# A change to a kernel

A Trainium2 kernel in Tile. Each change is traced through the code before it is run; then its result is given, and at the end why.

## The inputs

From the reference program:

~~~python
kernel_name = 'mk_adj_preln_d4_adj_64_76e23d'
~~~

The reference program's inputs, by name, type and shape:

~~~text
x: float32 [16, 1024, 64]
adj: float32 [16, 1024, 1024]
nodemask: bool [16, 1024]
L0_gnn_t: float32 []
L0_gnn_W1: float32 [128, 64]
L0_gnn_b1: float32 [64]
L0_gnn_W2: float32 [64, 64]
L0_gnn_b2: float32 [64]
L0_gnn_E1: float32 [128, 64]
L0_gnn_be1: float32 [64]
L0_gnn_E2: float32 [64, 1]
L0_gnn_be2: float32 [1]
L2_gnn_W1: float32 [64, 128]
L2_gnn_b1: float32 [128]
L2_gnn_W2: float32 [128, 64]
L2_gnn_b2: float32 [64]
L3_gnn_W_neighbors: float32 [64, 64]
L3_gnn_W_self: float32 [64, 64]
L3_gnn_bias: float32 [1, 64]
~~~

## The kernel

This version passes the check below. Parts that the changes do not touch are left out, as marked.

~~~python
from contextlib import ExitStack
import concourse.bass as bass
import concourse.tile as tile
from concourse import mybir
from concourse._compat import with_exitstack
F32 = mybir.dt.float32
F16 = mybir.dt.float16
BF = mybir.dt.bfloat16
I32 = mybir.dt.int32
U16 = mybir.dt.uint16
U8 = mybir.dt.uint8
AF = mybir.ActivationFunctionType
ALU = mybir.AluOpType
AX = mybir.AxisListType
P = 128
C = 64
NB = 8
N = 1024
G = 32
L = 32
NCG = 16
NK = 6
NP = 4
T_THRESH = 10.0
F_ID, F_SW, F_ROW, F_LIDX, F_SGN, F_S2, F_RK, F_END = 0, 128, 380, 385, 386, 387, 403, 915
B_SW, B_SW2, B_LB, B_END = 0, 252, 504, 3576
H_ID, H_OFF, H_ONE, H_G, H_PI, H_END = 0, 128, 256, 384, 516, 1028
I16 = mybir.dt.int16
GROUPS = [(0, 1, 38, 17), (1, 1, 20, 15), (2, 2, 18, 12), (4, 2, 16, 10), (6, 2, 13, 1)]
E_ID, E_ONE, E_CAP, E_LOW, E_CN, E_Q, E_END = 0, 128, 256, 264, 272, 280, 320
J_ID, J_BIG, J_OFF, J_ST, J_ROW, J_ONE, J_PI, J_NI, J_END = 0, 128, 256, 384, 896, 1920, 2048, 2176, 2184
PLACES = [22, 20, 18, 17, 16, 14, 13, 12]
PACKS = [(22, 2, 64), (24, 4, 32), (28, 10, 12)]
KB = 4
def _span(cap, low):
    return (low - 1) // 4, -(-3 * (cap - 1) // 4)
def _network(cap, low):
    n = 1
    while n < cap:
# ... lines 40 to 52 left out
    live, kept = set(range(lo, hi + 1)), []
# ... lines 54 to 60 left out
def _patterns(items):
# ... lines 62 to 66 left out
            def run(start, v):
                row = [start]
                while (z := (*x[:2], row[-1][2] + v[0], row[-1][3] + v[1])) in left:
                    row.append(z)
                return row
# ... lines 72 to 85 left out
    return out
def _program(cap, low):
    home, out = [0] * cap, []
    for layer in _network(cap, low):
        for greater in (True, False):
            items = [(home[i], home[j], i, j) for i, j, a, b in layer if (a if greater else b)]
            out += [(greater, p) for p in _patterns(items)]
        for i, j, _, _ in layer:
            home[i] ^= 1
            home[j] ^= 1
    lo, hi = _span(cap, low)
    return out, _patterns([(home[q], 0, q, q - lo) for q in range(lo, hi + 1)])
QT = sum((_span(cap, low)[1] + 1 - _span(cap, low)[0]) * n for _, n, cap, low in GROUPS)
@with_exitstack
def general_path(ctx: ExitStack, tc: tile.TileContext, t: dict, out: bass.AP):
    nc = tc.nc
    x_in, adj, nodemask = t["x"], t["adj"], t["nodemask"]
    B = x_in.shape[0]
    const = ctx.enter_context(tc.tile_pool(name="const", bufs=1))
    loads = ctx.enter_context(tc.tile_pool(name="loads", bufs=3))
    graph = ctx.enter_context(tc.tile_pool(name="graph", bufs=1))
    nodes = ctx.enter_context(tc.tile_pool(name="nodes", bufs=2))
    srt = ctx.enter_context(tc.tile_pool(name="srt", bufs=2))
    wpool = ctx.enter_context(tc.tile_pool(name="wpool", bufs=2))
    work = ctx.enter_context(tc.tile_pool(name="work", bufs=2))
    rows = ctx.enter_context(tc.tile_pool(name="rows", bufs=1))
    psum = ctx.enter_context(tc.tile_pool(name="psum", bufs=1, space=bass.MemoryType.PSUM))
    dram = ctx.enter_context(tc.tile_pool(name="dram", bufs=2, space=bass.MemoryType.DRAM))
    def bank(dt=F32):
        return psum.tile([P, 2048 // mybir.dt.size(dt)], dt, tag="t", name="pt", bufs=2)
    def big(shape, dt):
        return work.tile(shape, dt, tag="big", name="big", bufs=4)
    def mid(shape, dt):
        return work.tile(shape, dt, tag="mid", name="mid", bufs=4)
    cf = const.tile([P, F_END], F32, name="cf")
    nc.sync.dma_start(cf, t["cf"])
    cb = const.tile([P, B_END], BF, name="cb")
    nc.scalar.dma_start(cb, t["cb"])
    ch = const.tile([P, H_END], F16, name="ch")
    nc.scalar.dma_start(ch, t["ch"])
    identf, identh = cf[:, F_ID:F_ID + P], ch[:, H_ID:H_ID + P]
# ... lines 127 to 133 left out
    def swin(table, o):
        return table[:, 124 - o:252 - o]
    sw_f, sw_b, sw_b256 = cf[:, F_SW:F_SW + 252], cb[:, B_SW:B_SW + 252], cb[:, B_SW2:B_SW2 + 252]
    eps = const.tile([P, 1], F32, name="eps")
    nc.vector.memset(eps, 1e-5)
    def weight(name, n):
        w = const.tile([n, t[name].shape[1]], F32, name=name)
        nc.gpsimd.dma_start(w, t[name])
        return w
    def column(name, n):
        w = const.tile([n, 1], F32, name=name)
        nc.gpsimd.dma_start(w, t[name].rearrange("(n o) -> n o", o=1))
        return w
    def along(name, src):
        w = const.tile([P, C], F32, name=name)
        nc.gpsimd.dma_start(w, bass.AP(tensor=src.tensor, offset=src.offset, ap=[[0, P], [1, C]]))
        return w[:, None, :].to_broadcast([P, NB, C])
    w01, w02 = weight("L0_gnn_W1", 2 * C), weight("L0_gnn_W2", C)
    b01, b02 = column("L0_gnn_b1", C), along("b02", t["L0_gnn_b2"])
    w21, w22 = weight("L2_gnn_W1", C), weight("L2_gnn_W2", P)
    b21, b22 = column("L2_gnn_b1", P), along("b22", t["L2_gnn_b2"])
    w3n, w3s = weight("L3_gnn_W_neighbors", C), weight("L3_gnn_W_self", C)
    b3 = along("b3", t["L3_gnn_bias"])
    mask8 = const.tile([B * NB, P], U8, name="mask8")
    nc.gpsimd.dma_start(mask8, nodemask.rearrange("b (i p) -> (b i) p", p=P))
    maskf = const.tile([B * NB, P], F32, name="maskf")
# ... lines 160 to 162 left out
    mask = const.tile([P, B, NB], F32, name="mask")
    nc.vector.tensor_copy(mask.rearrange("p b i -> p (b i)"), pm[:, :B * NB])
    def preln(x):
        ha = nodes.tile([P, NB, C + 1], F32, name="ha")
        s = nodes.tile([P, 4, NB], F32, name="stat")
        xc = mid([P, NB, C], F32)
        sq = mid([P, NB, C], F32)
        nc.vector.tensor_reduce(s[:, 0], x, AX.X, ALU.add)
        nc.vector.tensor_scalar(s[:, 1], s[:, 0], 1.0 / C, None, op0=ALU.mult)
        nc.vector.tensor_tensor(xc, x, s[:, 1, :, None].to_broadcast([P, NB, C]), ALU.subtract)
        nc.scalar.activation(sq, xc, AF.Square)
        nc.vector.tensor_reduce(s[:, 2], sq, AX.X, ALU.add)
        nc.scalar.activation(s[:, 3], s[:, 2], AF.Sqrt, bias=eps, scale=1.0 / C)
        nc.vector.reciprocal(s[:, 2], s[:, 3])
        nc.vector.tensor_tensor(xc, xc, s[:, 2, :, None].to_broadcast([P, NB, C]), ALU.mult)
        nc.vector.tensor_scalar(ha[:, :, :C], xc, 0.0, None, op0=ALU.max)
        nc.gpsimd.memset(ha[:, :, C:], 1.0)
        return ha
    def transposed(h, dst):
        for q in range(2):
            p = bank()
            for u in range(4):
                nc.tensor.transpose(p[:C, u * P:(u + 1) * P], h[:, 4 * q + u, :C], identf)
            nc.scalar.copy(dst[:, q * 512:(q + 1) * 512], p[:C, :])
    def messages(h, adjt, dst, p0):
        for q in range(2):
            p = bank()
            for j in range(NB):
                nc.tensor.matmul(p[p0:p0 + C, :], h[:, j, :C], adjt[:, j, q * 512:(q + 1) * 512],
                                 start=j == 0, stop=j == NB - 1)
            nc.scalar.copy(dst[:, q * 512:(q + 1) * 512], p[p0:p0 + C, :])
    def per_node(p, lhs, w):
        for i in range(NB):
            nc.tensor.matmul(p[:, i * C:(i + 1) * C], lhs[:, i * P:(i + 1) * P], w, start=True, stop=True)
        return p.rearrange("p (i c) -> p i c", c=C)
    def load_graph(b):
        adjt = graph.tile([P, NB, N], F32, name="adjt")
        validt = graph.tile([P, NB, N], F16, name="validt")
        rems = [work.tile([P, NB // 2, N], U8, tag="cd", name="rem") for _ in range(2)]
        for i in range(NB):
            a = loads.tile([P, N], F32, name="a")
# ... lines 204 to 218 left out
            si = nodes.tile([P, 2], I32, name="si")
            nc.vector.tensor_scalar(si[:, 0:1], cum[:, N - 1:N], 1.0, None, op0=ALU.add)
            nc.vector.tensor_scalar(si[:, 1:2], si[:, 0:1], 1, None, op0=ALU.arith_shift_right)
            sf = nodes.tile([P, 4], F32, name="sf")
# ... lines 223 to 241 left out
        deg = graph.tile([P, 3, NB], F32, name="deg")
# ... lines 243 to 248 left out
        return adjt, validt, deg[:, 2]
    def layer0(x, adjt):
        ha = preln(x)
        zt = big([P, N], F32)
        transposed(ha, zt[:C])
        messages(ha, adjt, zt[C:], C)
        th = big([C, N], F32)
# ... lines 256 to 259 left out
        dh = per_node(bank(), th, w02)
        nc.vector.tensor_tensor(x, x, b02, ALU.add)
        nc.vector.tensor_tensor(x, x, dh, ALU.add)
    def layer1(x, adjt):
        ha = preln(x)
        den = nodes.tile([P, NB], F32, name="den")
# ... lines 266 to 285 left out
    def network(key, pay):
        def exchange(a, b, lo, hi, pa, pb, plo, phi, shape):
# ... lines 288 to 292 left out
            m = srt.tile([P, 512], F16, name="sm", bufs=1)
            d = srt.tile([P, 512], F16, name="sd", bufs=1)
# ... lines 295 to 303 left out
        def fresh():
            return (srt.tile([P, 512], F32, name="sk"),
                    None if pay is None else srt.tile([P, 512], F16, name="sp"))
        def step(size, mirror):
            nonlocal key, pay
            h = size // 2
            k2, p2 = fresh()
            def halves(v):
                if v is None:
                    return None, None
                v = v.rearrange("p (u v) -> p u v", v=size)
                return v[:, :, :h], (v[:, :, size - 1:h - 1:-1] if mirror else v[:, :, h:])
            (a, b), (lo, hi), (pa, pb), (plo, phi) = map(halves, (key, k2, pay, p2))
            exchange(a, b, lo, hi, pa, pb, plo, phi, (512 // size, h))
            key, pay = k2, p2
# ... lines 319 to 343 left out
    def rank_nodes(ha):
        key = srt.tile([P, 512], F32, name="sk")
# ... lines 346 to 360 left out
        scratch = dram.tile([G, C, L], F32, name="scratch")
# ... lines 362 to 364 left out
        split = srt.tile([P, 3, NCG, L], BF, name="split", bufs=1)
# ... lines 366 to 369 left out
        key = srt.tile([P, 512], F32, name="sk")
# ... lines 371 to 385 left out
        buk = srt.tile([P, NB, NCG, 4], F16, name="buk", bufs=1)
        bits = srt.tile([P, NP, NB, NCG, 4], F16, name="bits", bufs=1)
# ... lines 388 to 398 left out
    def positions(validt):
        kb = rows.tile([P, NK, N], F16, name="kb")
        kr = rows.tile([P, 512], F16, name="kr")
        coef = rows.tile([P, 512], F32, name="coef")
# ... lines 403 to 422 left out
    def bucket_weights(cg, buk, bits):
        bk = buk[:, :, cg, None, :]
        oh = wpool.tile([P, NB, G + 1, 4], BF, name="oh")
        nc.vector.tensor_tensor(oh, bk.to_broadcast([P, NB, G + 1, 4]),
                                iota_g[:, None].to_broadcast([P, NB, G + 1, 4]), ALU.is_equal)
        below = wpool.tile([P, NB, G, 4], BF, name="below")
        nc.vector.tensor_tensor(below, bk.to_broadcast([P, NB, G, 4]),
                                iota_g[:, None, 1:].to_broadcast([P, NB, G, 4]), ALU.is_lt)
        edge = wpool.tile([P, NB, G, 4], BF, name="edge", bufs=1)
        nc.vector.tensor_tensor(edge, oh[:, :, 1:], oh[:, :, :G], ALU.subtract)
        pieces = [wpool.tile([P, NB, G, 4], BF, name="piece", bufs=5) for _ in range(NP)]
# ... lines 434 to 438 left out
    def ts(o, a, s0, op0, s1=None, op1=None):
        if op1 is None:
            nc.vector.tensor_scalar(o, a, s0, None, op0=op0)
        else:
            nc.vector.tensor_scalar(o, a, s0, s1, op0=op0, op1=op1)
    SHR, AND = ALU.logical_shift_right, ALU.bitwise_and
    def bit_counts(w):
        c1, c2, c4, u = (rows.tile([P, 512], U16, name=n) for n in ("c1", "c2", "c4", "tmp"))
        tt = nc.vector.tensor_tensor
        ts(u, w, 1, SHR, 0x5555, AND)
        tt(c1, w, u, ALU.subtract)
        ts(u, c1, 2, SHR, 0x3333, AND)
        ts(c2, c1, 0x3333, AND)
        tt(c2, c2, u, ALU.add)
        ts(u, c2, 4, SHR)
        tt(c4, c2, u, ALU.add)
        ts(c4, c4, 0x0F0F, AND)
        return c1, c2, c4, u
    def select_bit(w0, w1, r):
        tt = nc.vector.tensor_tensor
        m, s, v = (rows.tile([P, 512], U16, name=n) for n in ("m", "s", "v"))
        def descend(n, first=False):
            tt(m, r, v, ALU.is_ge)
            tt(v, v, m, ALU.mult)
            tt(r, r, v, ALU.subtract)
            if first:
                ts(s, m, float(n), ALU.mult)
            else:
                ts(v, m, float(n), ALU.mult)
                tt(s, s, v, ALU.add)
# ... lines 469 to 475 left out
        top = rows.tile([P, 512], U16, name="top")
# ... lines 477 to 485 left out
        place = rows.tile([P, 512], BF, name="place", bufs=2)
        tt(place, s, top, ALU.add)
        return place
    def quantiles(ha, validt, split, buk, bits, kb, kr, coef):
        res = nodes.tile([P, NB, C], F32, name="res", bufs=1)
        for cgp in range(NCG // 2):
            acc = [psum.tile([P, 512], F32, name=n) for n in ("cu", "h0", "h1")]
            below_k = []
            for tl in range(4):
# ... lines 495 to 497 left out
                cd = work.tile([P, 2 + NP, 512], F16, name="cd")
                for i, w in enumerate(weights):
                    p = psum.tile([P, 512], F32, name="pg", bufs=2)
# ... lines 501 to 508 left out
                for k in range(NK):
                    pr = work.tile([P, 1 + NP, 512], BF, name="pr")
# ... lines 511 to 518 left out
            w0, w1, r = (rows.tile([P, 512], U16, name=n) for n in ("w0", "w1", "r"))
# ... lines 520 to 523 left out
            val = psum.tile([P, 512], F32, name="val")
            for tl in range(4):
                g, h = divmod(tl, 2)
                cg = 2 * cgp + g
                if h == 0:
                    tab = work.tile([P, 3, L, 4], BF, name="tab")
# ... lines 530 to 553 left out
            def part(v, h):
                v = v[:, 4 * h:4 * h + 4, :C].rearrange("p f (c g) -> p f g c", g=NCG)
                return v[:, :, 2 * cgp:2 * cgp + 2, :]
# ... lines 557 to 559 left out
    def layer2(b, x, validt):
        ha = preln(x)
        split, buk, bits = rank_nodes(ha)
        res = quantiles(ha, validt, split, buk, bits, *positions(validt))
        rt = big([P, N], F32)
        transposed(res, rt[:C])
        h1 = big([P, N], F32)
# ... lines 567 to 574 left out
        nc.vector.tensor_tensor(x, x, o[:, 0], ALU.add)
    def layer3(x, adjt, inv_deg):
        ha = preln(x)
        ht = big([P, N], F32)
        transposed(ha, ht[:C])
        mt = big([C, N], F32)
        messages(ha, adjt, mt, 0)
        o = big([P, 2, NB, C], F32)
        zn = per_node(bank(), mt, w3n)
        nc.vector.tensor_tensor(o[:, 0], zn, inv_deg[:, :, None].to_broadcast([P, NB, C]), ALU.mult)
        zs = per_node(bank(), ht[:C], w3s)
# ... lines 586 to 588 left out
    for b in range(B):
        x = nodes.tile([P, NB, C], F32, name="x")
        nc.gpsimd.dma_start(x, x_in[b].rearrange("(i p) c -> p i c", p=P))
        adjt, validt, inv_deg = load_graph(b)
# ... lines 593 to 598 left out
def direct_path(ctx: ExitStack, tc: tile.TileContext, t: dict, out: bass.AP, flag):
    nc = tc.nc
    x_in, adj, nodemask = t["x"], t["adj"], t["nodemask"]
    B = x_in.shape[0]
    const = ctx.enter_context(tc.tile_pool(name="const", bufs=1))
    loads = ctx.enter_context(tc.tile_pool(name="loads", bufs=2))
    graph = ctx.enter_context(tc.tile_pool(name="graph", bufs=1))
    nodes = ctx.enter_context(tc.tile_pool(name="nodes", bufs=2))
    lists = ctx.enter_context(tc.tile_pool(name="lists", bufs=2))
    work = ctx.enter_context(tc.tile_pool(name="work", bufs=2))
    raws = ctx.enter_context(tc.tile_pool(name="raws", bufs=1))
    psum = ctx.enter_context(tc.tile_pool(name="psum", bufs=1, space=bass.MemoryType.PSUM))
    dram = ctx.enter_context(tc.tile_pool(name="dram", bufs=2, space=bass.MemoryType.DRAM))
    tt, ts, act = nc.vector.tensor_tensor, nc.vector.tensor_scalar, nc.scalar.activation
    cf = const.tile([P, E_END], F32, name="ef")
    nc.sync.dma_start(cf, t["ef"])
    ch = const.tile([P, J_END], F16, name="eh")
    nc.scalar.dma_start(ch, t["eh"])
    identf, onesf = cf[:, E_ID:E_ID + P], cf[:, E_ONE:E_ONE + P]
# ... lines 618 to 622 left out
    eps = const.tile([P, 1], F32, name="eps")
    nc.vector.memset(eps, 1e-5)
    zero = const.tile([1, C], F32, name="zero")
    nc.vector.memset(zero, 0.0)
    bad = const.tile([P, NB], F32, name="bad")
    nc.vector.memset(bad, 0.0)
    def weight(name, n):
        w = const.tile([n, t[name].shape[1]], F32, name=name)
        nc.gpsimd.dma_start(w, t[name])
        return w
    def column(name, n):
        w = const.tile([n, 1], F32, name=name)
        nc.gpsimd.dma_start(w, t[name].rearrange("(n o) -> n o", o=1))
        return w
    def along(name, src):
        w = const.tile([P, C], F32, name=name)
        nc.gpsimd.dma_start(w, bass.AP(tensor=src.tensor, offset=src.offset, ap=[[0, P], [1, C]]))
        return w[:, None, :].to_broadcast([P, NB, C])
    w01, w02 = weight("L0_gnn_W1", 2 * C), weight("L0_gnn_W2", C)
    b01, b02 = column("L0_gnn_b1", C), along("b02", t["L0_gnn_b2"])
    w21, w22 = weight("L2_gnn_W1", C), weight("L2_gnn_W2", P)
    b21, b22 = column("L2_gnn_b1", P), along("b22", t["L2_gnn_b2"])
    w3n, w3s = weight("L3_gnn_W_neighbors", C), weight("L3_gnn_W_self", C)
    b3 = along("b3", t["L3_gnn_bias"])
    mask8 = lists.tile([B * NB, P], U8, tag="ab", name="mask8")
    nc.gpsimd.dma_start(mask8, nodemask.rearrange("b (i p) -> (b i) p", p=P))
    maskf = lists.tile([B * NB, P], F32, tag="ab", name="maskf")
    nc.vector.tensor_copy(maskf, mask8)
    pm = psum.tile([P, 512], F32, tag="t", name="pt", bufs=3)
    nc.tensor.transpose(pm[:, :B * NB], maskf, identf[:B * NB, :B * NB])
    mask = const.tile([P, B, NB], F32, name="mask")
# ... lines 654 to 656 left out
    clk = Clock()
    def after(dve=0.0, pe=0.0, act=0.0, lat=0.3):
        clk.dve += dve
        at = clk.dve
        if pe:
            clk.pe = at = max(clk.pe, at) + pe
        if act:
            clk.act = at = max(clk.act, at) + act
        return at + lat
    def bank(dt=F32):
        return psum.tile([P, 2048 // mybir.dt.size(dt)], dt, tag="t", name="pt", bufs=3)
    def bank2():
        return psum.tile([P, N], F32, tag="t2", name="pt2", bufs=2)
    def big(u, shape):
        return work.tile(shape, F32, tag=f"big{u}", name="big", bufs=2)
    def mid(u, shape):
        return work.tile(shape, F32, tag=f"mid{u}", name="mid", bufs=2)
    def preln(u, x, ha):
        s = nodes.tile([P, 4, NB], F32, name="stat")
        xc = mid(u, [P, NB, C])
        sq = mid(u, [P, NB, C])
        nc.vector.tensor_reduce(s[:, 0], x, AX.X, ALU.add)
        ts(s[:, 1], s[:, 0], 1.0 / C, None, op0=ALU.mult)
        tt(xc, x, s[:, 1, :, None].to_broadcast([P, NB, C]), ALU.subtract)
        act(sq, xc, AF.Square)
        yield after(1.5, act=0.65)
        nc.vector.tensor_reduce(s[:, 2], sq, AX.X, ALU.add)
        act(s[:, 3], s[:, 2], AF.Sqrt, bias=eps, scale=1.0 / C)
        yield after(0.7, act=1.0)
        nc.vector.reciprocal(s[:, 2], s[:, 3])
        tt(xc, xc, s[:, 2, :, None].to_broadcast([P, NB, C]), ALU.mult)
        act(ha[:, :, :C], xc, AF.Relu)
        yield after(0.9, act=0.65)
    def transposed(h, dst):
        for q in range(2):
            p = bank()
            for u in range(4):
                nc.tensor.transpose(p[:C, u * P:(u + 1) * P], h[:, 4 * q + u, :C], identf)
            nc.scalar.copy(dst[:, q * 512:(q + 1) * 512], p[:C, :])
        clk.pe = max(clk.pe, clk.dve) + 3
        clk.act = max(clk.act, clk.pe) + 1.2
    def messages(h, adjt, dst, p0, n=C):
        p = bank2()
        for j in range(NB):
            for q in range(2):
                s = slice(q * 512, (q + 1) * 512)
                nc.tensor.matmul(p[p0:p0 + n, s], h[:, j, :n], adjt[:, j, s], start=j == 0, stop=j == NB - 1)
        nc.scalar.copy(dst, p[p0:p0 + n, :])
    def per_node(p, lhs, w):
        for i in range(NB):
            nc.tensor.matmul(p[:, i * C:(i + 1) * C], lhs[:, i * P:(i + 1) * P], w, start=True, stop=True)
        return p.rearrange("p (i c) -> p i c", c=C)
    state = [dict() for _ in range(B)]
    done = set()
    queued = []
    def load_rows(k):
        if k < B * NB:
            a = loads.tile([P, N], F32, name="a", bufs=3)
            nc.sync.dma_start(a, adj[k // NB, k % NB * P:(k % NB + 1) * P, :])
            queued.append(a)
    def adjacency(b):
        g = state[b]
        adjt = graph.tile([P, NB, N], F32, name="adjt")
        nb = graph.tile([P, NB, N], F16, name="nb")
        mn = nodes.tile([P, 3, NB], F32, name="mn")
        for i in range(NB):
# ... lines 723 to 726 left out
            for q in range(2):
                p = bank()
                for u in range(4):
                    j = 4 * q + u
                    nc.tensor.transpose(p[:, u * P:(u + 1) * P], a[:, j * P:(j + 1) * P], identf)
                nc.scalar.copy(adjt[:, 4 * q:4 * q + 4, i * P:(i + 1) * P],
                               p.rearrange("p (u m) -> p u m", m=P))
            load_rows(NB * b + i + 3)
# ... lines 735 to 738 left out
        g.update(adjt=adjt, at=clk.act)
        done.add(("rows", b))
        si = nodes.tile([P, 2, NB], I32, name="si")
        sf = nodes.tile([P, 4, NB], F32, name="sf")
# ... lines 743 to 752 left out
        gone = graph.tile([P, NB, N], F16, name="gone")
        def flipped(i):
            nbt = lists.tile([P, NB, P], F16, name="nbt")
            p = bank(F16)
            for j in range(NB):
                nc.tensor.transpose(p[:, j * P:(j + 1) * P], nb[:, i, j * P:(j + 1) * P], identh)
            nc.scalar.copy(nbt, p.rearrange("p (j m) -> p j m", m=P))
            return nbt
        nbt = flipped(0)
        waiting = None
        for i in range(NB):
            following = flipped(i + 1) if i + 1 < NB else None
            p = bank2()
            for j in range(NB):
                o, e = j * P, (j // 4 + 1) * 512
                nc.tensor.matmul(p[:, o:e], nbt[:, j, :], stair[:, :e - o], start=j % 4 == 0, stop=j % 4 == 3)
            ab = lists.tile([P, N], F16, name="ab")
            for q in range(2):
                s = slice(q * 512, (q + 1) * 512)
                act(ab[:, s], p[:, s], AF.Abs, bias=sf[:, 2 + q, i:i + 1], scale=2.0)
            nbt = following
            ready = after(0, pe=3.7, act=2.4)
            if waiting:
                yield waiting[2]
                ts(gone[:, waiting[0], :], waiting[1], sf[:, 1, waiting[0]:waiting[0] + 1], -1.0,
                   op0=ALU.is_equal, op1=ALU.mult)
                clk.dve += 0.5
            waiting = (i, ab, ready)
        yield waiting[2]
        ts(gone[:, waiting[0], :], waiting[1], sf[:, 1, waiting[0]:waiting[0] + 1], -1.0,
           op0=ALU.is_equal, op1=ALU.mult)
        clk.dve += 0.5
        keys_d = dram.tile([N, N], F16, name="keys_d")
        ms = nodes.tile([P, NB], F32, name="ms")
        for i in range(NB):
            p = bank2()
            for q in range(2):
# ... lines 790 to 797 left out
                if i // 4 == q:
                    nc.tensor.matmul(p[:, i * P:(i + 1) * P], identh, big_i, start=False, stop=True)
            act(nb[:, i, :], p, AF.Relu)
            nc.sync.dma_start(keys_d[i * P:(i + 1) * P], nb[:, i, :])
            act(p, p, AF.Sign, accum_out=ms[:, i:i + 1])
            yield after(0, pe=4.5, act=2.3) - 4.0
        mv = nodes.tile([P, NB], F32, name="mv")
        act(mv, ms, AF.Copy, bias=512.0, scale=0.5)
        yield clk.act + 0.3
        key = nodes.tile([P, NB], F32, name="key")
        nc.vector.scalar_tensor_tensor(key, ms, 512.0, cn8, op0=ALU.mult, op1=ALU.add)
        neg = nodes.tile([P, NB], F32, name="neg")
        ts(neg, key, -1.0, None, op0=ALU.mult)
        p = bank2()
        for q in range(2):
            spread = lists.tile([P, 4, P], F32, tag="ab", name="spread")
            tt(spread, identf[:, None, :].to_broadcast([P, 4, P]),
               key[:, 4 * q:4 * q + 4, None].to_broadcast([P, 4, P]), ALU.mult)
            nc.tensor.matmul(p[:, q * 512:(q + 1) * 512], onesf, spread.rearrange("p j m -> p (j m)"),
                             start=True, stop=True)
        over = nodes.tile([P, NB], F32, name="over")
        for i in range(NB):
            sink = lists.tile([P, N], F16, tag="ab", name="sink")
            act(sink, p, AF.Sign, bias=neg[:, i:i + 1], accum_out=over[:, i:i + 1])
        yield after(1.6, pe=1.3, act=10.5)
        pos = nodes.tile([P, NB], I32, name="pos", bufs=5)
        ts(pos, over, 0.5, 511.5, op0=ALU.mult, op1=ALU.add)
        pi = nodes.tile([P, 2, NB], I32, name="pi")
        ts(pi[:, 0], pos, P - 1, None, op0=ALU.bitwise_and)
        ts(pi[:, 1], pos, 7, None, op0=ALU.arith_shift_right)
        ph = nodes.tile([P, 2, NB], F16, name="ph")
        nc.vector.tensor_copy(ph, pi)
        low = lists.tile([P, NB, P], F16, tag="ab", name="low")
        tt(low, pidx[:, None, :].to_broadcast([P, NB, P]), ph[:, 0, :, None].to_broadcast([P, NB, P]), ALU.is_equal)
        high = nodes.tile([P, NB, NB], F16, name="high")
        tt(high, pidx[:, None, :NB].to_broadcast([P, NB, NB]), ph[:, 1, :, None].to_broadcast([P, NB, NB]),
           ALU.is_equal)
        both = nodes.tile([P, 2, NB, NB], F16, name="both")
# ... lines 836 to 841 left out
        m = nodes.tile([P, NB], F32, name="m", bufs=3)
        nc.scalar.copy(m, p[:, NB:2 * NB])
        yield after(2.3, pe=1.2, act=0.2) - 0.2
        node = nodes.tile([P, NB], I32, name="node", bufs=3)
# ... lines 846 to 849 left out
    def neighbour_lists(b):
        g = state[b]
        ks = []
        def load_keys(i):
            if i < NB:
                k = lists.tile([P, N], F16, name="k", bufs=KB)
                nc.gpsimd.indirect_dma_start(k, None, g["keys_d"],
                                             bass.IndirectOffsetOnAxis(ap=g["node"][:, i:i + 1], axis=0))
                clk.pool = max(clk.pool, clk.dve) + 1.3
                ks.append((k, clk.pool + 3.5))
# ... lines 860 to 862 left out
        found = lists.tile([P, total], F32, name="found", bufs=1)
        m = g["m"]
        o = 0
        for b0, n, cap, _ in GROUPS:
            for i in range(b0, b0 + n):
# ... lines 868 to 873 left out
                for r in range(1, -(-cap // 8)):
# ... lines 875 to 880 left out
                    most = nodes.tile([P, 8], U16, name="most")
# ... lines 882 to 888 left out
        index = lists.tile([P, total], I32, name="index")
        ts(index, found, -1.0, float(N), op0=ALU.mult, op1=ALU.add)
        pack_d = dram.tile([len(PACKS), P], I32, name="pack_d")
        pack = nodes.tile([P, len(PACKS)], I32, name="pack")
# ... lines 893 to 896 left out
        s = nodes.tile([P, 2, NB], F32, name="s")
# ... lines 898 to 901 left out
        at = nodes.tile([P, 3, NB], F32, name="at")
        for k in range(3):
            ts(at[:, k], m, (k + 1) / 4, -(k + 1) / 4, op0=ALU.mult, op1=ALU.add)
        far = lists.tile([P, 3, QT], F32, name="far", bufs=1)
        o = 0
        for b0, n, cap, low in GROUPS:
# ... lines 908 to 917 left out
        done.add(("index", b))
        yield after(1.7, act=1.7)
        wts = lists.tile([P, QT], F32, name="wts", bufs=3)
        tt(wts, far[:, 0], far[:, 2], ALU.add)
        tt(wts, wts, far[:, 1], ALU.add)
        clk.dve += 0.4
        g.update(wts=wts)
        done.add(("lists", b))
    def layers(b):
        g = state[b]
        adjt = g["adjt"]
        x = nodes.tile([P, NB, C], F32, name="x", bufs=3)
        nc.sync.dma_start(x, x_in[b].rearrange("(i p) c -> p i c", p=P))
        yield max(g["at"], clk.dve + 3)
        ha = nodes.tile([P, NB, C + 1], F32, name="ha")
        yield from preln(0, x, ha)
        zt = big(0, [P, N])
        transposed(ha, zt[:C])
        messages(ha, adjt, zt[C:], C)
        tt(x, x, b02, ALU.add)
        yield after(0.7, pe=10.5, act=1.1)
        th = big(0, [C, N])
        for q in range(2):
            p = bank()
            nc.tensor.matmul(p[:C, :], w01, zt[:, q * 512:(q + 1) * 512], start=True, stop=True)
            act(th[:, q * 512:(q + 1) * 512], p[:C, :], AF.Tanh, bias=b01)
        dh = per_node(bank(), th, w02)
        yield after(0, pe=1.3, act=2.8) + 2.8
        tt(x, x, dh, ALU.add)
        clk.dve += 0.7
        ha = nodes.tile([P, NB, C + 1], F32, name="ha")
# ... lines 949 to 955 left out
        adjt_d = dram.tile([NB, P, N], F32, name="adjt_d", bufs=5)
        deg = nodes.tile([P, 3, NB], F32, name="deg", bufs=5)
        for j in range(NB):
            act(adjt[:, j], adjt[:, j], AF.Copy, accum_out=deg[:, 0, j:j + 1])
            nc.sync.dma_start(adjt_d[j], adjt[:, j])
        done.add(("adjt", b))
        yield after(0, pe=10.5, act=1.1) + 2.5
        clk.act += 10
        den = nodes.tile([P, NB, 1], F32, name="den")
# ... lines 965 to 972 left out
        ha = nodes.tile([P, NB, C + 1], F32, name="h2", bufs=3)
# ... lines 974 to 983 left out
    def gathers(b):
        g = state[b]
        yield max(g["rows_at"], clk.pool)
        for k, (b0, n, cap, _) in enumerate(GROUPS):
            while not (b == 0 or ("sort", b - 1, k) in done):
                yield None
            raw = raws.tile([P, cap, n * C], F32, name=f"raw{k}")
# ... lines 991 to 997 left out
            if k == 0:
                packed = nodes.tile([P, len(PACKS) * C], F32, name="packed", bufs=1)
# ... lines 1000 to 1003 left out
                rows_d = dram.tile([len(PACKS), P, C], F32, name="rows_d")
# ... lines 1005 to 1024 left out
    def sum_set(dims):
        offsets = [0]
        for c, d, _ in dims:
            offsets = [o + d * k for o in offsets for k in range(c)]
        return offsets
    def view(v, first, dims, w):
        a = v[:, first, :]
        ap = [a.ap[0], *[[s * w, c] for c, s in dims if c > 1], [1, w]]
        if len(ap) > 2 and ap[-2][0] == w:
            ap[-2:] = [[1, w * ap[-2][1]]]
        return bass.AP(tensor=a.tensor, offset=a.offset, ap=ap)
    def sorts(b):
        g = state[b]
        agg_d = dram.tile([N, C], F32, name="agg_d")
        agg = nodes.tile([P, NB, C], F32, name="agg", bufs=1)
        for k, (b0, n, cap, low) in enumerate(GROUPS):
# ... lines 1041 to 1045 left out
            other = work.tile([P, cap, w], F32, tag="other", name="other", bufs=1)
# ... lines 1047 to 1066 left out
            half = nodes.tile([P, C], F32, name="half")
            sums = [agg[:, b0 + ii] for ii in range(n)] if n == 2 else [agg[:, b0], half]
            for e, (s, i, j) in enumerate(places):
                for ii in range(n):
# ... lines 1071 to 1087 left out
    def tail(b):
        g = state[b]
        x, ha, adjt_d = g["x"], g["h2"], g["adjt_d"]
        yield g["agg_at"]
        res = nodes.tile([P, NB, C], F32, name="res", bufs=1)
# ... lines 1093 to 1095 left out
        clk.pool = max(clk.pool, clk.dve) + 10.5
# ... lines 1097 to 1099 left out
        rt = big(1, [C, N])
        transposed(res, rt)
        h1 = big(1, [P, N])
        for q in range(2):
            p = bank()
            nc.tensor.matmul(p, w21, rt[:, q * 512:(q + 1) * 512], start=True, stop=True)
            act(h1[:, q * 512:(q + 1) * 512], p, AF.Relu, bias=b21)
        y = per_node(bank(), h1, w22)
        yield after(0, pe=2.2, act=1.5) + 3.2
        o = mid(1, [P, NB, C])
        tt(o, y, b22, ALU.add)
# ... lines 1111 to 1113 left out
        ats = []
        def load_part(k):
            if k < 2 * NB:
                a = loads.tile([P, 512], F32, name="at", bufs=3)
                nc.sync.dma_start(a, adjt_d[k % NB][:, k // NB * 512:(k // NB + 1) * 512])
                ats.append(a)
        for k in range(3):
            load_part(k)
        ha = nodes.tile([P, NB, C + 1], F32, name="ha")
        yield from preln(1, x, ha)
        ht = big(1, [C, N])
        transposed(ha, ht)
        zs = per_node(bank(), ht, w3s)
        tt(x, x, b3, ALU.add)
        yield after(0.7, pe=3, lat=0.5)
        tt(x, x, zs, ALU.add)
        clk.dve += 0.7
        mt = big(1, [C, N])
        for q in range(2):
            p = psum.tile([P, 512], F32, name="tm")
            for j in range(NB):
                k = NB * q + j
                nc.tensor.matmul(p[:C, :], ha[:, j, :C], ats[k], start=j == 0, stop=j == NB - 1)
                load_part(k + 3)
                clk.pe = max(clk.pe, clk.dve) + 0.65
                if j < NB - 1:
                    yield clk.dve + 2.0
            nc.scalar.copy(mt[:, q * 512:(q + 1) * 512], p[:C, :])
            yield after(0, act=0.6) + 0.1
        zn = per_node(bank(), mt, w3n)
        yield after(0, pe=2.6)
        o = mid(1, [P, NB, C])
        tt(o, zn, g["inv_deg"][:, :, None].to_broadcast([P, NB, C]), ALU.mult)
# ... lines 1147 to 1152 left out
    wcol = const.tile([P, 3], F32, name="wcol")
    for k, w in enumerate((0.25, 0.5, 0.25)):
        nc.vector.memset(wcol[:, k:k + 1], w)
    zcol = const.tile([P, 1], F32, name="zcol")
    nc.vector.memset(zcol, 0.0)
    programs = [_program(cap, low) for _, _, cap, low in GROUPS]
    h_ds = [dram.tile([N + 1, C], F32, name=f"h_d{k}", bufs=1) for k in range(3)]
    for h_d in h_ds:
        nc.gpsimd.dma_start(h_d[N:N + 1], zero)
    def over_graphs(step, *needs):
        for b in range(B):
            while any(b >= back and (what, b - back) not in done for what, back in needs):
                yield None
            yield from step(b)
# ... lines 1167 to 1174 left out
    for k in range(3):
        load_rows(k)
    with tc.manual_schedule():
        ready = [0.0] * len(streams)
# ... lines 1179 to 1194 left out
    one = nodes.tile([P, 1], F32, name="one")
# ... lines 1196 to 1200 left out
def kernel_body(ctx: ExitStack, tc: tile.TileContext, t: dict, out: bass.AP):
    nc = tc.nc
    pool = ctx.enter_context(tc.tile_pool(name="flag", bufs=1))
    flag = pool.tile([1, 1], I32, name="flag")
    direct_path(tc, t, out, flag)
    many = nc.values_load(flag[:1, :1], min_val=0, max_val=P)
    with tc.If(many > 0):
        general_path(tc, t, out)
# ... lines 1209 to 1214 left out
    for b0, n, cap, low in GROUPS:
# ... lines 1216 to 1272 left out
_INS = ['x', 'adj', 'nodemask', 'L0_gnn_W1', 'L0_gnn_b1', 'L0_gnn_W2', 'L0_gnn_b2', 'L2_gnn_W1', 'L2_gnn_b1',
        'L2_gnn_W2', 'L2_gnn_b2', 'L3_gnn_W_neighbors', 'L3_gnn_W_self', 'L3_gnn_bias']
def kernel(**inputs):
# ... lines 1276 to 1285 left out
    for name, a in given.items():
        arrays[f"in_{name}_dram"] = a
        t[name] = nc.dram_tensor(f"in_{name}_dram", a.shape, _mybir.dt.from_np(a.dtype), kind="ExternalInput").ap()
    out = nc.dram_tensor("out_0_dram", given["x"].shape, _mybir.dt.float32, kind="ExternalOutput").ap()
# ... lines 1290 to 1294 left out
~~~

## The check

Each version is built for the chip and then run in the instruction-level simulator with its race detector on. The run must end, and the outputs must be finite and agree with the reference within bounds. A version can fail by a data race, a semaphore race, a deadlock, NaN or inf, wrong values, a read of memory that it has not written, or a refusal by the build. The simulator fills memory that was never written with NaN and refuses most reads of bytes that still belong to an earlier tile. Tile gives a tile its slot at its first write; tiles of one tag take their slots in the order in which the code first writes them, while other ready work may be reordered; a deadlock over slots is found when the kernel is built. The race detector takes semaphore waits and drains, with what follows from them, as order. Queue order serves between TensorE's matmuls and transposes, except in the row-tile case below; on another engine it does not order a compute instruction's write after an earlier compute instruction's read, whatever the distance. It also counts as data races, when nothing orders them, two engines on one PSUM bank and 32-partition quadrant, reads included; two matmuls from different row tiles of one tiling mode into one bank and quadrant; and two Pool instructions in which different Q7 cores both read or both write the same 16 partitions, the cores being counted from each operand's start partition. A wait on an engine's compute instruction covers its earlier compute instructions. Most reads of SBUF or PSUM bytes last written under another tensor's name are refused, padding included.

## Change 1, to the kernel above

~~~diff
--- before.py
+++ after.py
@@ -622,31 +622,37 @@
     jrow, onerow = ch[0:1, J_ROW:J_ROW + N], ch[0:1, J_ONE:J_ONE + P]
     eps = const.tile([P, 1], F32, name="eps")
     nc.vector.memset(eps, 1e-5)
-    zero = const.tile([1, C], F32, name="zero")
-    nc.vector.memset(zero, 0.0)
     bad = const.tile([P, NB], F32, name="bad")
     nc.vector.memset(bad, 0.0)
     def weight(name, n):
         w = const.tile([n, t[name].shape[1]], F32, name=name)
         nc.gpsimd.dma_start(w, t[name])
         return w
-    def column(name, n):
-        w = const.tile([n, 1], F32, name=name)
-        nc.gpsimd.dma_start(w, t[name].rearrange("(n o) -> n o", o=1))
+    def column(name, n, twice=1):
+        w = const.tile([twice * n, 1], F32, name=name)
+        for u in range(twice):
+            nc.gpsimd.dma_start(w[u * n:(u + 1) * n], t[name].rearrange("(n o) -> n o", o=1))
+        return w
+    def both_halves(name, apart=0):
+        w = const.tile([P, t[name].shape[1] + apart], F32, name=name)
+        if apart:
+            nc.vector.memset(w, 0.0)
+        for u in range(2):
+            nc.gpsimd.dma_start(w[u * C:(u + 1) * C, u * apart:u * apart + t[name].shape[1]], t[name])
         return w
     def along(name, src):
         w = const.tile([P, C], F32, name=name)
         nc.gpsimd.dma_start(w, bass.AP(tensor=src.tensor, offset=src.offset, ap=[[0, P], [1, C]]))
         return w[:, None, :].to_broadcast([P, NB, C])
-    w01, w02 = weight("L0_gnn_W1", 2 * C), weight("L0_gnn_W2", C)
-    b01, b02 = column("L0_gnn_b1", C), along("b02", t["L0_gnn_b2"])
-    w21, w22 = weight("L2_gnn_W1", C), weight("L2_gnn_W2", P)
+    w01, w02 = weight("L0_gnn_W1", 2 * C), both_halves("L0_gnn_W2", C)
+    b01, b02 = column("L0_gnn_b1", C, 2), along("b02", t["L0_gnn_b2"])
+    w21, w22 = both_halves("L2_gnn_W1"), weight("L2_gnn_W2", P)
     b21, b22 = column("L2_gnn_b1", P), along("b22", t["L2_gnn_b2"])
-    w3n, w3s = weight("L3_gnn_W_neighbors", C), weight("L3_gnn_W_self", C)
+    w3n, w3s = both_halves("L3_gnn_W_neighbors", C), both_halves("L3_gnn_W_self", C)
     b3 = along("b3", t["L3_gnn_bias"])
-    mask8 = lists.tile([B * NB, P], U8, tag="ab", name="mask8")
+    mask8 = lists.tile([B * NB, P], U8, tag="nbt", name="mask8")
     nc.gpsimd.dma_start(mask8, nodemask.rearrange("b (i p) -> (b i) p", p=P))
-    maskf = lists.tile([B * NB, P], F32, tag="ab", name="maskf")
+    maskf = lists.tile([B * NB, P], F32, tag="ab", name="maskf", bufs=1)
     nc.vector.tensor_copy(maskf, mask8)
     pm = psum.tile([P, 512], F32, tag="t", name="pt", bufs=3)
     nc.tensor.transpose(pm[:, :B * NB], maskf, identf[:B * NB, :B * NB])
@@ -668,7 +674,7 @@
     def bank2():
         return psum.tile([P, N], F32, tag="t2", name="pt2", bufs=2)
     def big(u, shape):
-        return work.tile(shape, F32, tag=f"big{u}", name="big", bufs=2)
+        return work.tile(shape, F32, tag=f"big{u}", name="big", bufs=1)
     def mid(u, shape):
         return work.tile(shape, F32, tag=f"mid{u}", name="mid", bufs=2)
     def preln(u, x, ha):
@@ -702,18 +708,28 @@
                 s = slice(q * 512, (q + 1) * 512)
                 nc.tensor.matmul(p[p0:p0 + n, s], h[:, j, :n], adjt[:, j, s], start=j == 0, stop=j == NB - 1)
         nc.scalar.copy(dst, p[p0:p0 + n, :])
-    def per_node(p, lhs, w):
-        for i in range(NB):
-            nc.tensor.matmul(p[:, i * C:(i + 1) * C], lhs[:, i * P:(i + 1) * P], w, start=True, stop=True)
+    def paired(h, dst):
+        p = bank()
+        for q in range(4):
+            nc.tensor.transpose(p[:, q * P:(q + 1) * P], h[:, 2 * q:2 * q + 2, :].rearrange("p u c -> p (u c)"), identf)
+        nc.scalar.copy(dst, p)
+        clk.pe = max(clk.pe, clk.dve) + 1.5
+        clk.act = max(clk.act, clk.pe) + 0.7
+    def per_node(p, lhs, w, n):
+        o = NB // n * C
+        for i in range(n):
+            nc.tensor.matmul(p[:, i * o:(i + 1) * o], lhs[:, i * P:(i + 1) * P], w, start=True, stop=True)
         return p.rearrange("p (i c) -> p i c", c=C)
+    def even(v, u):
+        return v.rearrange("c (q u p) -> c u q p", u=2, p=P)[:, u]
     state = [dict() for _ in range(B)]
     done = set()
     queued = []
     def load_rows(k):
-        if k < B * NB:
-            a = loads.tile([P, N], F32, name="a", bufs=3)
-            nc.sync.dma_start(a, adj[k // NB, k % NB * P:(k % NB + 1) * P, :])
-            queued.append(a)
+        if k < B * NB // 2:
+            a = loads.tile([P, 2, N], F32, name="a", bufs=2)
+            nc.sync.dma_start(a, adj[k // 4, k % 4 * 2 * P:(k % 4 + 1) * 2 * P, :].rearrange("(u p) n -> p u n", p=P))
+            queued.extend((a[:, 0], a[:, 1]))
     def adjacency(b):
         g = state[b]
         adjt = graph.tile([P, NB, N], F32, name="adjt")
@@ -731,7 +747,8 @@
                     nc.tensor.transpose(p[:, u * P:(u + 1) * P], a[:, j * P:(j + 1) * P], identf)
                 nc.scalar.copy(adjt[:, 4 * q:4 * q + 4, i * P:(i + 1) * P],
                                p.rearrange("p (u m) -> p u m", m=P))
-            load_rows(NB * b + i + 3)
+            if i % 2:
+                load_rows((NB * b + i) // 2 + 2)
             for q in range(2):
                 s = slice(q * 512, (q + 1) * 512)
                 act(nb[:, i, s], nb[:, i, s], AF.Copy, accum_out=mn[:, q, i:i + 1])
@@ -766,20 +783,19 @@
             for j in range(NB):
                 o, e = j * P, (j // 4 + 1) * 512
                 nc.tensor.matmul(p[:, o:e], nbt[:, j, :], stair[:, :e - o], start=j % 4 == 0, stop=j % 4 == 3)
-            ab = lists.tile([P, N], F16, name="ab")
             for q in range(2):
                 s = slice(q * 512, (q + 1) * 512)
-                act(ab[:, s], p[:, s], AF.Abs, bias=sf[:, 2 + q, i:i + 1], scale=2.0)
+                act(gone[:, i, s], p[:, s], AF.Abs, bias=sf[:, 2 + q, i:i + 1], scale=2.0)
             nbt = following
             ready = after(0, pe=3.7, act=2.4)
             if waiting:
-                yield waiting[2]
-                ts(gone[:, waiting[0], :], waiting[1], sf[:, 1, waiting[0]:waiting[0] + 1], -1.0,
+                yield waiting[1]
+                ts(gone[:, waiting[0], :], gone[:, waiting[0], :], sf[:, 1, waiting[0]:waiting[0] + 1], -1.0,
                    op0=ALU.is_equal, op1=ALU.mult)
                 clk.dve += 0.5
-            waiting = (i, ab, ready)
-        yield waiting[2]
-        ts(gone[:, waiting[0], :], waiting[1], sf[:, 1, waiting[0]:waiting[0] + 1], -1.0,
+            waiting = (i, ready)
+        yield waiting[1]
+        ts(gone[:, waiting[0], :], gone[:, waiting[0], :], sf[:, 1, waiting[0]:waiting[0] + 1], -1.0,
            op0=ALU.is_equal, op1=ALU.mult)
         clk.dve += 0.5
         keys_d = dram.tile([N, N], F16, name="keys_d")
@@ -798,7 +814,8 @@
                 if i // 4 == q:
                     nc.tensor.matmul(p[:, i * P:(i + 1) * P], identh, big_i, start=False, stop=True)
             act(nb[:, i, :], p, AF.Relu)
-            nc.sync.dma_start(keys_d[i * P:(i + 1) * P], nb[:, i, :])
+            if i % 2:
+                nc.sync.dma_start(keys_d[(i - 1) * P:(i + 1) * P].rearrange("(u p) n -> p u n", p=P), nb[:, i - 1:i + 1])
             act(p, p, AF.Sign, accum_out=ms[:, i:i + 1])
             yield after(0, pe=4.5, act=2.3) - 4.0
         mv = nodes.tile([P, NB], F32, name="mv")
@@ -810,14 +827,14 @@
         ts(neg, key, -1.0, None, op0=ALU.mult)
         p = bank2()
         for q in range(2):
-            spread = lists.tile([P, 4, P], F32, tag="ab", name="spread")
+            spread = lists.tile([P, 4, P], F32, tag="ab", name="spread", bufs=1)
             tt(spread, identf[:, None, :].to_broadcast([P, 4, P]),
                key[:, 4 * q:4 * q + 4, None].to_broadcast([P, 4, P]), ALU.mult)
             nc.tensor.matmul(p[:, q * 512:(q + 1) * 512], onesf, spread.rearrange("p j m -> p (j m)"),
                              start=True, stop=True)
         over = nodes.tile([P, NB], F32, name="over")
         for i in range(NB):
-            sink = lists.tile([P, N], F16, tag="ab", name="sink")
+            sink = lists.tile([P, N], F16, tag="ab", name="sink", bufs=1)
             act(sink, p, AF.Sign, bias=neg[:, i:i + 1], accum_out=over[:, i:i + 1])
         yield after(1.6, pe=1.3, act=10.5)
         pos = nodes.tile([P, NB], I32, name="pos", bufs=5)
@@ -827,7 +844,7 @@
         ts(pi[:, 1], pos, 7, None, op0=ALU.arith_shift_right)
         ph = nodes.tile([P, 2, NB], F16, name="ph")
         nc.vector.tensor_copy(ph, pi)
-        low = lists.tile([P, NB, P], F16, tag="ab", name="low")
+        low = lists.tile([P, NB, P], F16, tag="ab", name="low", bufs=1)
         tt(low, pidx[:, None, :].to_broadcast([P, NB, P]), ph[:, 0, :, None].to_broadcast([P, NB, P]), ALU.is_equal)
         high = nodes.tile([P, NB, NB], F16, name="high")
         tt(high, pidx[:, None, :NB].to_broadcast([P, NB, NB]), ph[:, 1, :, None].to_broadcast([P, NB, NB]),
@@ -917,7 +934,7 @@
         g.update(index=index, pack=pack)
         done.add(("index", b))
         yield after(1.7, act=1.7)
-        wts = lists.tile([P, QT], F32, name="wts", bufs=3)
+        wts = lists.tile([P, QT], F32, name="wts", bufs=2)
         tt(wts, far[:, 0], far[:, 2], ALU.add)
         tt(wts, wts, far[:, 1], ALU.add)
         clk.dve += 0.4
@@ -936,13 +953,13 @@
         messages(ha, adjt, zt[C:], C)
         tt(x, x, b02, ALU.add)
         yield after(0.7, pe=10.5, act=1.1)
-        th = big(0, [C, N])
+        th = mid(0, [P, 512])
+        p = bank()
         for q in range(2):
-            p = bank()
-            nc.tensor.matmul(p[:C, :], w01, zt[:, q * 512:(q + 1) * 512], start=True, stop=True)
-            act(th[:, q * 512:(q + 1) * 512], p[:C, :], AF.Tanh, bias=b01)
-        dh = per_node(bank(), th, w02)
-        yield after(0, pe=1.3, act=2.8) + 2.8
+            nc.tensor.matmul(p[q * C:(q + 1) * C, :], w01, even(zt, q), start=True, stop=True)
+        act(th, p, AF.Tanh, bias=b01)
+        dh = per_node(bank(), th, w02, 4)
+        yield after(0, pe=1.3, act=2.1) + 2.8
         tt(x, x, dh, ALU.add)
         clk.dve += 0.7
         ha = nodes.tile([P, NB, C + 1], F32, name="ha")
@@ -957,7 +974,8 @@
         deg = nodes.tile([P, 3, NB], F32, name="deg", bufs=5)
         for j in range(NB):
             act(adjt[:, j], adjt[:, j], AF.Copy, accum_out=deg[:, 0, j:j + 1])
-            nc.sync.dma_start(adjt_d[j], adjt[:, j])
+            if j % 2:
+                nc.sync.dma_start(adjt_d[j - 1:j + 1].rearrange("u p n -> p u n"), adjt[:, j - 1:j + 1])
         done.add(("adjt", b))
         yield after(0, pe=10.5, act=1.1) + 2.5
         clk.act += 10
@@ -1064,7 +1082,7 @@
             places = []
             for (s, _, i, j), dims in result:
                 places += [(s, i + u, j + u) for u in sum_set(dims)]
-            half = nodes.tile([P, C], F32, name="half")
+            half = nodes.tile([P, C], F32, name="half", bufs=1)
             sums = [agg[:, b0 + ii] for ii in range(n)] if n == 2 else [agg[:, b0], half]
             for e, (s, i, j) in enumerate(places):
                 for ii in range(n):
@@ -1097,14 +1115,14 @@
         yield clk.pool + 3.5
         tt(res, res, ha[:, :, :C], ALU.add)
         clk.dve += 0.7
-        rt = big(1, [C, N])
-        transposed(res, rt)
+        rt = mid(1, [P, 512])
+        paired(res, rt)
         h1 = big(1, [P, N])
-        for q in range(2):
+        for u in range(2):
             p = bank()
-            nc.tensor.matmul(p, w21, rt[:, q * 512:(q + 1) * 512], start=True, stop=True)
-            act(h1[:, q * 512:(q + 1) * 512], p, AF.Relu, bias=b21)
-        y = per_node(bank(), h1, w22)
+            nc.tensor.matmul(p, w21[u * C:(u + 1) * C], rt[u * C:(u + 1) * C], start=True, stop=True)
+            act(even(h1, u), p.rearrange("p (q m) -> p q m", m=P), AF.Relu, bias=b21)
+        y = per_node(bank(), h1, w22, 8)
         yield after(0, pe=2.2, act=1.5) + 3.2
         o = mid(1, [P, NB, C])
         tt(o, y, b22, ALU.add)
@@ -1113,34 +1131,34 @@
         clk.dve += 2.1
         ats = []
         def load_part(k):
-            if k < 2 * NB:
-                a = loads.tile([P, 512], F32, name="at", bufs=3)
-                nc.sync.dma_start(a, adjt_d[k % NB][:, k // NB * 512:(k // NB + 1) * 512])
+            if k < NB:
+                a = loads.tile([P, N], F32, name="at", bufs=3)
+                nc.sync.dma_start(a, adjt_d[k])
                 ats.append(a)
         for k in range(3):
             load_part(k)
-        ha = nodes.tile([P, NB, C + 1], F32, name="ha")
+        ha = nodes.tile([P, NB, C], F32, name="ha")
         yield from preln(1, x, ha)
-        ht = big(1, [C, N])
-        transposed(ha, ht)
-        zs = per_node(bank(), ht, w3s)
+        ht = mid(1, [P, 512])
+        paired(ha, ht)
+        zs = per_node(bank(), ht, w3s, 4)
         tt(x, x, b3, ALU.add)
         yield after(0.7, pe=3, lat=0.5)
         tt(x, x, zs, ALU.add)
         clk.dve += 0.7
-        mt = big(1, [C, N])
-        for q in range(2):
-            p = psum.tile([P, 512], F32, name="tm")
-            for j in range(NB):
-                k = NB * q + j
-                nc.tensor.matmul(p[:C, :], ha[:, j, :C], ats[k], start=j == 0, stop=j == NB - 1)
-                load_part(k + 3)
-                clk.pe = max(clk.pe, clk.dve) + 0.65
-                if j < NB - 1:
-                    yield clk.dve + 2.0
-            nc.scalar.copy(mt[:, q * 512:(q + 1) * 512], p[:C, :])
-            yield after(0, act=0.6) + 0.1
-        zn = per_node(bank(), mt, w3n)
+        p = psum.tile([P, 512], F32, name="tm")
+        for j in range(NB):
+            for q in range(2):
+                nc.tensor.matmul(p[q * C:(q + 1) * C, :], ha[:, j, :], even(ats[j], q),
+                                 start=j == 0, stop=j == NB - 1)
+            load_part(j + 3)
+            clk.pe = max(clk.pe, clk.dve) + 1.3
+            if j < NB - 1:
+                yield clk.dve + 4.0
+        mt = mid(1, [P, 512])
+        nc.scalar.copy(mt, p)
+        yield after(0, act=0.6) + 0.1
+        zn = per_node(bank(), mt, w3n, 4)
         yield after(0, pe=2.6)
         o = mid(1, [P, NB, C])
         tt(o, zn, g["inv_deg"][:, :, None].to_broadcast([P, NB, C]), ALU.mult)
@@ -1158,7 +1176,7 @@
     programs = [_program(cap, low) for _, _, cap, low in GROUPS]
     h_ds = [dram.tile([N + 1, C], F32, name=f"h_d{k}", bufs=1) for k in range(3)]
     for h_d in h_ds:
-        nc.gpsimd.dma_start(h_d[N:N + 1], zero)
+        nc.gpsimd.dma_start(h_d[N:N + 1], w02[:1, C:])
     def over_graphs(step, *needs):
         for b in range(B):
             while any(b >= back and (what, b - back) not in done for what, back in needs):
@@ -1172,7 +1190,7 @@
         over_graphs(neighbour_lists, ("keys", 0), ("gathers", 2), ("sorts", 3)),
         over_graphs(sorts, ("lists", 0)),
     ]
-    for k in range(3):
+    for k in range(2):
         load_rows(k)
     with tc.manual_schedule():
         ready = [0.0] * len(streams)
~~~

### Trace

1. The hunks, in order.
 - `zero` goes. `column` gets `twice`. `both_halves` is new. `w02`, `w3n`, `w3s` become [128,128], `w21` becomes [128,128] and `b01` becomes [128,1].
 - `mask8` moves to tag "nbt", and `maskf` takes "ab" with bufs=1.
 - `big` drops to bufs=1.
 - `paired` and `even` are new, and `per_node` takes `n`.
 - `load_rows` moves pairs [P,2,N] with bufs=2.
 - `ab` goes, and `gone` takes the Abs result in place.
 - `keys_d` and `adjt_d` are written two blocks per DMA.
 - `spread`, `sink` and `low` get bufs=1, `wts` 2 and `half` 1.
 - Layer 0's `th`, and the tail's `rt`, `ht` and `mt`, become `mid` tiles [P,512]. "at" becomes [P,N].
 - The tail's two passes into "tm" become one, over two partition halves.
 - `h_d[N:N+1]` is fed from `w02[:1, C:]`, and the preload runs twice.

2. Weights. `both_halves("L0_gnn_W2", C)` makes 64+64=128 columns and memsets all of them. DMA u=0 writes rows 0-63, columns 0-63; u=1 writes rows 64-127, columns 64-127. Row 0, columns 64-127 stay 0.0, so `w02[:1, C:]` is a written [1,64] of zeros. `both_halves("L2_gnn_W1")` has apart=0, so both DMAs fill columns 0-127 and no byte is left unwritten. `b01` gets two 64-row DMAs.

3. Does the block-diagonal arithmetic hold? `paired`, q=0, transposes blocks 0 and 1 as 128 columns: partitions 0-63 hold block 0's channels and 64-127 block 1's. q=3 takes blocks 6 and 7. `per_node(..., 4)` has o = 8//4*64 = 128. Matmul i=0 fills columns 0-127 with blocks 0 and 1, and i=3 fills 384-511 with blocks 6 and 7. The rearrangement by c=64 gives 8 blocks in order. With n=8, o=64 as before. The transpose input must be contiguous per pair: `res` is [P,NB,C], and the tail's `ha` is now [P,NB,C], so "p u c -> p (u c)" is a plain run.

4. Layer 0. `even(zt, q)` views (4,2,128) and picks blocks q, q+2, q+4, q+6, 512 columns in all. The outputs go to partitions 0-63 and 64-127 of one bank, so column i*128+m of `th` holds blocks 2i and 2i+1 in its halves, as `w02` expects. The moving operand has two free dimensions, 4x128, against a flat 512 output. The counts agree, one bank is used, and nothing printed forbids it.

5. Could the `start` flags in one bank clear each other? In the tail, j=0, q=0 starts partitions 0-63 of "tm" and q=1 starts 64-127. The Trainium skill's PSUM page says the cleared region is the bank on the quadrants written. Quadrants 0-1 and 2-3 are disjoint, so the interleaved groups for j=0..7 stay whole. K is 128 in all of them, so there is one row tile and two column tiles, which the same page allows in one bank.

6. Row tiles. `w21[u * C:(u + 1) * C]` with `rt[u * C:...]` contracts 64 rows at partition 0 and then at 64. These are different row tiles, which would collide in one bank. `p = bank()` sits inside `for u`, so each takes its own bank, and reuse of a bank waits for the ACT read. Both operands start at the same partition. u=0 lands in blocks 0,2,4,6 of `h1` and u=1 in 1,3,5,7, so all 1024 columns are written before `per_node(..., 8)`.

7. Row loading. The preload gives k=0,1. At b=0, i=1, `load_rows(2)` takes the slot of pair 0, whose two halves served i=0 and i=1. At i=7 it asks for k=5; at b=1, i=1, (8+1)//2+2=6. The sequence has no gap and ends at B*4-1. k=5 reads `adj[1, 256:512]`, which is right. The pop from `queued` is left out, but two [P,N] views per tile keep the old order.

8. `gone` in place. ACT writes `gone[:, i, s]` for both halves, then DVE rewrites the same access pattern, F16 to F16, as `ab` was. Trip 0 is rewritten during trip 1, and trip 7 after the loop. Nothing printed reads it earlier. The slot (bufs=1) belonged to the previous graph, whose adjacency step is already emitted.

9. Paired stores. `keys_d` at i=1 stores `nb[:, 0:2]` to rows 0-255, after both Relus; i=7 stores rows 768-1023. `adjt_d[j-1:j+1]` likewise runs for j=1,3,5,7. "u p n -> p u n" matches [P,2,N], partitions stay in dim 0, and every row is covered.

10. Single slots. `spread` q=1 waits for the matmul of q=0, emitted earlier. The eight `sink` writes are successive ACT outputs, each released by its own instruction. `low` follows. `zt` is the only printed user of big0 and `h1` of big1. Mid1 runs `rt`, `o`, `xc`, `sq`, `ht`, `mt`, `o` over two slots. `ht` displaces `sq`, `mt` displaces `xc` after the Relu, and the last `o` displaces `ht` after `zs`. `th` displaces `sq` in mid0. "at" has 3 slots, and `load_part(j + 3)` follows the matmuls on `ats[j]`.

11. Does `wts` at bufs=2 close a cycle? It is written at the end of `neighbour_lists(b)` and displaces the tile of b-2. Its consumers are presumably in `sorts`, whose lines are left out. The guards printed on earlier graphs are ("gathers", 2) and ("sorts", 3). The second matched three slots exactly; two slots would want sorts(b-2) emitted first. Of the sorts, `gathers(b-2)` itself waits only on `("sort", b - 3, k)`. So the order comes from the stream picker, which is left out. sorts(0) may start once lists(0) is done, and by wts(2) two whole list steps have gone by, so a balanced picker gets there. A picker that favours lists would leave the write in front of its own release. This stays open.

12. Space, in bytes per partition. Growth: "a" 12288 to 16384, +4096; "at" 6144 to 12288, +6144; three weights +256 each, 768; sum 11008. Savings: two `big` tags 8192, "ab" 2048, `zero` 256, `half` 256, and `wts` QT*4. QT is 25+13+24+22+20=104, so 416. The sum is 11168. The net is -160, so the pools do not grow. PSUM tags are unchanged.

13. `half` at bufs=1: group k's tile follows group k-1's in one stream, in order. Left-out calls of `per_node` with the old signature would fail, but none is printed.

14. Weighing. Layout, zero regions, row tiles, coverage and space all close. The riskiest new access is the K=64 pair at partitions 0 and 64, closed by `p = bank()` inside the `u` loop. The one open point is the slot of `wts` against the emission order of `sorts`, a possible deadlock at build. No printed line makes it certain, so a pass is the forecast.

Verdict before the run: it passes the check (chance of passing: 70 in 100).

### Result

The version deadlocked.

~~~text
DeadlockException: Deadlock detected!
Tile pt_5615 (needed by I-5616, InstMatmult from kernel.py::747) is waiting for a slot of tag 't' of pool 'psum' (bufs=3); all of that tag's slots are held by pt_5565, pt_5571, pt_5609.
Tile raw3_5442 (needed by I-5446, InstDMACopy from kernel.py::1036) is waiting for a slot of tag 'raw3' (without tag= or offset=, a tile's tag is its name) of pool 'raws' (bufs=1); all of that tag's slots are held by raw3_3851.
Tile wts_5388 (needed by I-5389, InstTensorTensor from kernel.py::938) is waiting for a slot of tag 'wts' (without tag= or offset=, a tile's tag is its name) of pool 'lists' (bufs=2); all of that tag's slots are held by wts_2691, wts_4431.
If the tiles on a line above must be live at the same time, raise bufs= for their tag or give some of them another tag.
  line 1308, in kernel: with _tile.TileContext(nc) as tc:
~~~

## Trying a fix

Step 11 found this fault: wts_5388 wants a slot of 'wts' at bufs=2 while wts_2691 and wts_4431 hold both. raw3_5442 and pt_5615 likely queue behind it. With two slots kept, the repair must emit sorts(b - 2) before that write; a guard there does so.

~~~diff
--- before.py
+++ after.py
@@ -935,4 +935,6 @@
         done.add(("index", b))
         yield after(1.7, act=1.7)
+        while b >= 2 and ("sorts", b - 2) not in done:
+            yield None
         wts = lists.tile([P, QT], F32, name="wts", bufs=2)
         tt(wts, far[:, 0], far[:, 2], ALU.add)
~~~

With the wait, the readers of the wts tile of b - 2 are emitted before the write that displaces it. sorts(b - 2) needs only lists and gathers of that graph or earlier ones, and index(b) is already announced, so no cycle is expected. No space is added. The risk is the left-out stream picker, the left-out point where "sorts" is marked done, or a second fault in left-out code; a pass is more likely. Chance of passing: 77 in 100.

The patched version passed the check.

The run confirms that waiting for `sorts(b - 2)` before the `wts` write removes the deadlock with two slots kept; the patched version was not run on a chip. It is a cure. It gives up freedom to emit that write and `("lists", b)` earlier. Changing `("sorts", 3)` to `("sorts", 2)` is another place, untested, and would hold back the whole list step. That `sorts(b - 2)` closes no cycle rested partly on left-out lines.

## Why change 1 failed

On one engine, a hand-ordered producer may be emitted before the consumer that frees its slot only while a spare slot is left. The rule comes from the code and the message. Before the change, three slots matched the guard `("sorts", 3)`: graph 3's tile displaced graph 0's only after `sorts(0)` was emitted. `over_graphs` tests `b >= back`, so with two slots no printed guard held graph 2's write back until `sorts(0)` was emitted. That `sorts` holds the last readers of `wts` stands in left-out lines; the message and the patch that passed bear it out.

On a chip. The build stops while the instructions are being ordered, so no program exists and nothing reaches a chip.

The trace in hindsight. Step 11 found the place and the right distance: "two slots would want sorts(b-2) emitted first". It then assumed "a balanced picker gets there", and step 14 turned the open point into a pass.

The printed lines were enough to doubt that. `("sorts", 3)` is off for b=2. Of the guards left, `("keys", 0)` names no sort and `("gathers", 2)` needs only the gathers of graph 0, which `not (b == 0 or ("sort", b - 1, k) in done)` lets run with no sort emitted. Only the order that the left-out stream picker happens to give could keep the lowered count safe.

Step 11 even described the stall, an order that "would leave the write in front of its own release", but did not make it the forecast. The space sum of step 12, a net of -160 bytes, holds, and the patched version leaves it as it was.

To carry over. When a change lowers `bufs` of a tile that passes between hand-ordered streams, compare the new count with the distance in the printed guards. If the guards let a producer be emitted before the consumer that frees its slot, count it as a deadlock risk, not as closed by a presumed stream order.
